# A change to a kernel

A Trainium2 kernel in raw Bass. Each change is traced through the code before it is run; then its result is given, and at the end why.

## The inputs

From the reference program:

~~~python
kernel_name = 'mk_gnn_ffn_d4_gnn_r16_9f5d5f'
~~~

The reference program's inputs, by name, type and shape:

~~~text
x: float32 [625, 768]
src: int32 [10000]
dst: int32 [10000]
edge_type_3: int32 [10000]
node_type_3: int32 [625]
L0_gnn_t: float32 []
L0_gnn_W1: float32 [768, 1536]
L0_gnn_b1: float32 [1536]
L0_gnn_bn_gamma: float32 [1536]
L0_gnn_bn_beta: float32 [1536]
L0_gnn_bn_mean: float32 [1536]
L0_gnn_bn_var: float32 [1536]
L0_gnn_W2: float32 [1536, 768]
L0_gnn_b2: float32 [768]
L0_ffn_gate_w: float32 [8, 768]
L0_ffn_w1: float32 [8, 768, 192]
L0_ffn_b1: float32 [8, 192]
L0_ffn_w2: float32 [8, 192, 768]
L0_ffn_b2: float32 [8, 768]
L1_gnn_W1: float32 [768, 768]
L1_gnn_b1: float32 [768]
L1_gnn_W2: float32 [768, 768]
L1_gnn_b2: float32 [768]
L1_ffn_router_w: float32 [8, 768]
L1_ffn_w1: float32 [8, 128, 768]
L1_ffn_w2: float32 [8, 768, 128]
L2_gnn_W1: float32 [1024, 768]
L2_gnn_att_src1: float32 [8, 128]
L2_gnn_att_dst1: float32 [8, 128]
L2_gnn_b1: float32 [1024]
L2_gnn_W2: float32 [768, 1024]
L2_gnn_att_src2: float32 [1, 768]
L2_gnn_att_dst2: float32 [1, 768]
L2_gnn_b2: float32 [768]
L2_ffn_slot_params: float32 [768, 8, 4]
L2_ffn_scale: float32 []
L2_ffn_W_down: float32 [8, 768, 96]
L2_ffn_b_down: float32 [8, 96]
L2_ffn_W_up: float32 [8, 96, 768]
L2_ffn_b_up: float32 [8, 768]
L3_gnn_node_emb: float32 [3, 128]
L3_gnn_w_rel1: float32 [3, 896, 896]
L3_gnn_w_root1: float32 [896, 896]
L3_gnn_b1: float32 [896]
L3_gnn_w_rel2: float32 [3, 896, 768]
L3_gnn_w_root2: float32 [896, 768]
L3_gnn_b2: float32 [768]
L3_gnn_w_rel3: float32 [3, 768, 768]
L3_gnn_w_root3: float32 [768, 768]
L3_gnn_b3: float32 [768]
L3_ffn_gate_w: float32 [8, 768]
L3_ffn_w1: float32 [8, 768, 192]
L3_ffn_b1: float32 [8, 192]
L3_ffn_w2: float32 [8, 192, 768]
L3_ffn_b2: float32 [8, 768]
~~~

## The kernel

This version passes the check below. Parts that the changes do not touch are left out, as marked.

~~~python
import numpy as np
import concourse.bass as bass
import concourse.mybir as mybir
from concourse.alu_op_type import AluOpType as ALU
from contextlib import ExitStack
f32, f32r = mybir.dt.float32, mybir.dt.float32r
bf16, i16, i32, u32 = mybir.dt.bfloat16, mybir.dt.int16, mybir.dt.int32, mybir.dt.uint32
ACT = mybir.ActivationFunctionType
AX = mybir.AxisListType
P = 128
NODES, D = 625, 768
NT, TN = 5, 125
NP = NODES + 1
CH = [(0, 314), (314, 312)]
KD = D // P
EDGES = 10000
ET = EDGES // TN
HALF = NP // 2
FRACTION = 2.0 ** -12
SPAN = 16
SPANS = ET // SPAN
assert SPAN * SPANS == ET and SPAN * TN < 2048
ROUNDER = 1.5 * 2.0 ** 23
TYPE_DIM = 128
D1 = D + TYPE_DIM
K1 = D1 // P
RELS = 3
EXPERTS = 8
HEADS, HEAD_DIM = 8, 128
SLOTS = 32
# ... lines 31 to 37 stand in the diff
UP_UNITS = dict(g0=12, f0=12, f1=8, f3=12)
# ... lines 39 to 53 left out
FIRST_UNIT, at = {}, 0
for kind, key in SEQ_A + SEQ_B + SEQ_C:
# ... lines 56 to 60 left out
COLS, at = {}, 0
# ... lines 62 to 67 left out
def plan_groups():
    groups = []
    where = {}
    def add(label, idx, sem, value):
        where[label, idx] = len(groups)
        groups.append((sem, value))
    def several(label, n, sem, first=0, per=1):
# ... lines 75 to 95 left out
    def rows(c):
        for i in range(2):
            add("g2p_asT", 2 * c + i, "g2p_asT_read", 2 * c + i + 1)
        for i in range(4):
# ... lines 100 to 115 stand in the diff
    several("g0_xT", 2 * NT, "g0_xT_copied")
# ... lines 117 to 139 left out
    attention_groups("g2p", HEADS)
# ... lines 141 to 157 left out
    for key, k in (("g3a", K1), ("g3b", K1), ("g3c", KD)):
# ... lines 159 to 168 left out
def families():
    table = {}
    def family(kind, totals):
        base = 0
        for layer, total in totals:
            table[layer + "_" + kind] = (kind, base)
            base += total
    def each(layers, total):
        return [(s, total) for s in layers.split()]
# ... lines 178 to 181 left out
        for layer in "f0_x f1_x g2_x f2_x g3a_h g3b_h g3c_h f3_x".split():
# ... lines 183 to 186 left out
    family("T_pad", each("g0_x f0_x f1_x g2_x f2_x g3a_h g3b_h g3c_h f3_x", 2))
    for layer in "g0_x f0_x f1_x g2_x f2_x g3a_h g3b_h g3c_h f3_x".split():
# ... lines 189 to 195 stand in the diff
    family("bias_full", [("g0", 16), ("f0", 64), ("g1", 16), ("g1b", 16), ("g2", 16), ("f2", 16), ("g3a", 16),
                         ("g3b", 16), ("g3c", 16), ("f3", 64)])
# ... lines 198 to 201 left out
    for kind in ("rounded", "whole", "counted"):
        family(kind, each("A R0 R1", SPANS * NT))
    family("whole_added", each("A R0 R1", (SPANS - 1) * NT))
# ... lines 205 to 211 stand in the diff
        family(kind, [("g2p", n * HEADS), ("g2q", n)])
    family("asT_read", [("g2p", 8), ("g2q", 2)])
# ... lines 214 to 217 left out
def network(nc, x_in, edges_in, wa, wb, wc, cols_in, bias_in, rows_in, att_in, scalars_in, w_down_in,
            w_up_in, emb_in, types_in, out):
    ctx = ExitStack()
    with ctx:
        sems = {}
        def S(event):
            name = FAMILY.get(event, (event, 0))[0]
            if name not in sems:
                sems[name] = ctx.enter_context(nc.semaphore(name))
            return sems[name]
        def E(event, count):
            return S(event), count + FAMILY.get(event, (event, 0))[1]
# ... lines 230 to 241 left out
        def at_(name, shape, dt, off):
            return nc.alloc_sbuf_tensor_at(name, shape, dt, offset=off)
# ... lines 244 to 246 left out
        XT = region(2 * up32(K1 * NP * 4) + 64)
        HT = region(2 * 12 * NP * 4)
        NM = region(2 * NT * D1 * 4)
        xt_lo_off = XT + up32(K1 * NP * 4)
# ... lines 251 to 253 left out
        nm_hi = at_("nm_hi", [TN, NT, D1], f32r, NM)
        nm_lo = at_("nm_lo", [TN, NT, D1], f32r, NM + NT * D1 * 4)
        xn = at_("xn", [TN, NT, D], f32, HT)
        e_hi = at_("e_hi", [TN, NT, D], f32r, HT + 15360)
        e_lo = at_("e_lo", [TN, NT, D], f32r, HT + 30720)
        acc = at_("acc", [TN, NT, D1], f32, HT)
        rel = at_("rel", [TN, RELS, NT, NP], f32r, HT + 17920)
# ... lines 261 to 267 left out
        HD = HEAD_DIM + 2
        h1 = at_("h1", [TN, NT, HEADS, HD], f32, NM)
# ... lines 270 to 273 left out
        prob = [at_(f"prob{i}", [TN, NT, NP], f32, XT + i * up32(NT * NP * 4)) for i in range(2)]
        uB = [at_(f"uB{i}", [TN, 2, NP], f32, XT + 2 * up32(NT * NP * 4) + i * up32(2 * NP * 4)) for i in range(2)]
# ... lines 276 to 278 left out
        sp_hi = at_("sp_hi", [P, KD, SLOTS], f32r, XT + up32(KD * NP * 4))
        sp_lo = at_("sp_lo", [P, KD, SLOTS], f32r, xt_lo_off + up32(KD * NP * 4))
        adj = new("adj", [TN, NT, NP], f32r)
# ... lines 282 to 311 left out
        sp_tmp = at_("sp_tmp", [P, KD, SLOTS], f32, tmp_off)
        used_small = [0]
        def sm(n):
            a = used_small[0]
            used_small[0] += n
            assert used_small[0] <= SMALL
            return small[:, a:a + n]
        stats, moments, rstd = sm(NT * 12), sm(NT * 2), sm(NT)
        t_col, slot_scale, tiny, rounder, unrounder = (sm(1) for _ in range(5))
        dinv, rel_inv = sm(NT), sm(RELS * NT)
        peak, peak_all = sm(8), sm(2)
        bn_s, bn_b = sm(12), sm(12)
        iota8, rel_index = sm(8), sm(1)
        logit8, prob8, hot8, top8, idx8f = (sm(NT * 8) for _ in range(5))
# ... lines 326 to 332 stand in the diff
        asT = at_("asT", [2, NP], f32, gat_small)
        uT = at_("uT", [HEADS, NP], f32, gat_small + up32(NP * 4))
        vT = at_("vT", [HEADS, NP], f32, gat_small + 2 * up32(NP * 4))
        assert gat_small + 3 * up32(NP * 4) <= NM + 2 * NT * D1 * 4
        head_sel = at_("head_sel", [HEADS, HEADS, P], f32, ht_lo_off + 8 * NP * 4)
        uv = at_("uv", [TN, 2, NT, 8], f32, ht_lo_off + 8 * NP * 4 + 4096)
        asB = at_("asB", [TN, 2, NP], f32, tmp_off)
        mean = at_("mean", [TN, 2, NT, HEAD_DIM], f32, tmp_off)
# ... lines 341 to 347 left out
        def f2_new(name, shape):
            off = f2s[0]
            f2s[0] += up32(int(np.prod(shape[1:])) * 4)
            assert f2s[0] <= NM + 2 * NT * D1 * 4
            return at_(name, shape, f32, off)
# ... lines 353 to 355 left out
        logitsT, combineT = f2_new("logitsT", [SLOTS, NP]), f2_new("combineT", [SLOTS, NP])
        tildeT = f2_new("tildeT", [P, KD, SLOTS])
# ... lines 358 to 370 stand in the diff
        whole_parts = {"A": at_("whole_parts_A", [TN, NT, HALF], f32, HT + 52224),
                       "R": at_("whole_parts_R", [TN, NT, HALF], f32, xt_lo_off)}
# ... lines 373 to 377 left out
        def bank(label, i):
            return banks[WHERE[label, i] % 8]
        def col(name, i=None):
            a, b = COLS[name]
            return cols[:, a:b] if i is None else cols[:, a + i:a + i + 1]
        def await_group(engine, label, i):
            engine.wait_ge(*E("group_closed", WHERE[label, i] + 1))
        def f(ap):
            return ap.bitcast(f32)
# ... lines 387 to 501 left out
        def _(act):
            done = [0]
            def link(ins):
                done[0] += 1
                ins.then_inc(S("act_step"), 1)
                act.wait_ge(*E("act_step", done[0]))
# ... lines 508 to 514 left out
            def root_of_variance(s):
                act.wait_ge(*E(s + "_var", 1))
                act.activation(rstd[0:TN], rstd[0:TN], ACT.Sqrt).then_inc(S(s + "_std"), 1)
            def xT_high(label, k):
                for i in range(2 * NT):
                    n, (a, b) = i // 2, ((0, 4), (4, k))[i % 2]
                    await_group(act, label, i)
# ... lines 522 to 530 stand in the diff
                    ft, (c0, cn) = i // 2, CH[i % 2]
# ... lines 532 to 573 left out
            def expert_layer(s, tiles, func, biased):
                root_of_variance(s)
                xT_high(s + "_xT", KD)
                for c, (c0, cn) in enumerate(CH):
                    await_group(act, s + "_routerT", c)
                    act.activation(router_T[:, c0:c0 + cn], bank(s + "_routerT", c)[0:EXPERTS, 0:cn], ACT.Copy
                                   ).then_inc(S(s + "_routerT_read"), 1)
                act.wait_ge(*E(s + "_shifted", 1))
                act.activation(prob8[0:TN], prob8[0:TN], ACT.Exp).then_inc(S(s + "_exp"), 1)
                hidden(s, tiles, func, (lambda m: dict(bias=col(s + "_b1", m))) if biased else (lambda m: {}),
                       s + "_weighted")
# ... lines 585 to 617 left out
            for i in range(2 * NT):
                n, (a, b) = i // 2, ((0, 4), (4, KD))[i % 2]
                await_group(act, "g0_xT", i)
                act.activation(xT_full[:, a:b, n * TN:(n + 1) * TN],
                               bank("g0_xT", i)[:, 0:(b - a) * TN].rearrange("p (k n) -> p k n", n=TN),
                               ACT.Copy).then_inc(S("g0_xT_copied"), 1)
# ... lines 624 to 637 left out
            act.activation(dinv[0:TN], dinv[0:TN], ACT.Sqrt).then_inc(S("g1_dinv"), 1)
# ... lines 639 to 642 left out
            expert_layer("f0", 12, ACT.Gelu, True)
# ... lines 644 to 650 stand in the diff
            for i in range(2 * NT):
# ... lines 652 to 671 left out
            def attention(layer, heads):
                act.wait_ge(*E(layer + "_max_done", NT * heads))
                def head_out(h):
                    for i, (a, b) in enumerate(((0, 4), (4, NT))):
# ... lines 676 to 678 left out
                        act.activation(head_T[:, a * TN:b * TN], bank("g2p_outT", 2 * h + i)[:, 0:(b - a) * TN],
# ... lines 680 to 702 stand in the diff
            act.wait_ge(*E("g2p_scores", 8 * 2 * NT))
            act.dma_start(att[:, :, 0:D], att_in[2:4, 0:D].unsqueeze(0).to_broadcast([TN, 2, D])
                          ).then_inc(S("g2q_att_full"), 16)
            for i in range(2 * NT):
                n, c = i % NT, i // NT
                await_group(act, "g2b", i)
                act.activation(h2[:, n, c * 384:(c + 1) * 384], bank("g2b", i)[0:TN, 0:384], ACT.Copy
# ... lines 710 to 719 stand in the diff
            xT_high("f2_xT", KD)
# ... lines 721 to 731 left out
            fill_bias("g3a_bias_full", 4, D1)
# ... lines 733 to 746 stand in the diff
                    act.wait_ge(*E("g3a_acc", 2 * NT))
# ... lines 748 to 755 left out
        def _(dve):
            done = [0]
            def link(ins):
                done[0] += 1
                ins.then_inc(S("dve_step"), 1)
                dve.wait_ge(*E("dve_step", done[0]))
# ... lines 762 to 768 stand in the diff
                            last = node_stats(n, c)
                    link(last)
                for n in range(NT):
                    last = dve.bn_aggr(moments[0:TN, 2 * n:2 * n + 2], stats[0:TN, 12 * n:12 * n + 12])
                link(last)
                TS(rstd[0:TN], moments[0:TN].rearrange("p (n k) -> p n k", k=2)[:, :, 1], LN_EPS, None, ALU.add
# ... lines 775 to 780 stand in the diff
            def add_bias(s, n_cols=D):
# ... lines 782 to 788 left out
            def xT_low_half(label, k):
                clear_pad(label + "_pad")
                for i in range(2 * NT):
# ... lines 792 to 794 left out
                    TT(xT_lo[:, a:b, at], bank(label, i)[:, 0:(b - a) * TN].rearrange("p (k n) -> p k n", n=TN),
                       f(xT_hi[:, a:b, at]), ALU.subtract).then_inc(S(label + "_low"), 1)
            def nodes_low(width, src, high, low):
                for n in range(NT):
# ... lines 799 to 805 stand in the diff
                TT(dst_place[:], dst_place[:], edge[:, 1], ALU.add).then_inc(S("dst_split"), 1)
                TS(dst_adds[:], dst_adds[:], FRACTION - 1.0, 1.0, ALU.mult, ALU.add).then_inc(S("dst_split"), 1)
                dve.wait_ge(*E("dst_split", 3 * (sweeps[0][0] != "A") + 3))
                def hot(label, source, t, k):
                    TS(src_hot[:, k], iota[:, 0:NODES], source[:, bass.ds(t, 1)], None, ALU.is_equal
                       ).then_inc(S(label + "_hot"), 1)
                    TS(dst_hot[:, k], iota[:, 0:HALF + 1], dst_place[:, bass.ds(t, 1)], dst_adds[:, bass.ds(t, 1)],
                       ALU.is_equal, ALU.mult).then_inc(S(label + "_hot"), 1)
                def settle(label, target, span):
                    for s in range(NT):
                        i = span * NT + s
                        dve.wait_ge(*E(label + "_rounded", i + 1))
                        if span and (i >= NT + 4 or label == "R1"):
                            dve.wait_ge(*E(label + "_fraction_added", max(0, min(i - NT - 3, (SPANS - 2) * NT))))
                            if i - 4 >= (SPANS - 1) * NT:
                                dve.wait_ge(*E(label + "_fraction_summed", i - 3 - (SPANS - 1) * NT))
                        dst = fraction_parts[:, i % 4] if span else target[:, s, HALF:NP]
                        STT(dst, rounded[:, i % 2], -ROUNDER, bank(label, i)[0:TN, 0:HALF],
                            ALU.add, ALU.subtract).then_inc(S(label + "_counted"), 1)
# ... lines 825 to 829 left out
                for n, (label, source, target, span) in enumerate(spans):
                    first, used = span * SPAN, span * (SPAN - 1)
                    for t in range(OSLOTS):
                        if n:
                            before, last = spans[n - 1][0], spans[n - 1][3]
                            if t < OSLOTS - 1:
                                dve.wait_ge(*E(before + "_hot_used", last * (SPAN - 1) + SPAN - OSLOTS + t + 1))
                            else:
                                await_group(dve, before, last * NT + NT - 1)
                        hot(label, source, first + t, t)
# ... lines 840 to 845 stand in the diff
                            hot(label, source, q * OSLOTS + (first + k), k)
# ... lines 847 to 854 left out
            def add_to_nodes(s, label, factor=None, between=None):
                for i in range(2 * NT):
# ... lines 857 to 861 left out
                    else:
                        STT(x[:, n, at], bank(label, i)[0:TN, 0:384], factor[0:TN, n:n + 1], x[:, n, at],
                            ALU.mult, ALU.add).then_inc(S(s + "_x"), 1)
# ... lines 865 to 952 left out
            def expert_layer(s, tiles, measured=True):
                layer_norm(s, lambda n: xn[:, n], measured)
                dve.memset(cpad[:], 0.0).then_inc(S(s + "_cpad_clear"), 1)
                dve.memset(f(cT_hi[:, NODES:NP]), 0.0).then_inc(S(s + "_cT_pad"), 1)
                dve.memset(f(cT_lo[:, NODES:NP]), 0.0).then_inc(S(s + "_cT_pad"), 1)
                xT_low_half(s + "_xT", KD)
                route(s)
                hidden_low(s, tiles, True)
                add_to_nodes(s, s + "_down")
# ... lines 962 to 1007 left out
            for j in range(2 * KD + 1):
                if j < 2 * KD:
                    (c0, cn), ft = CH[j % 2], j // 2
                    at, T, R = slice(c0, c0 + cn), tmp[:, j % 2, 0:cn], tmp[:, 2 + j % 2, 0:cn]
                    dve.wait_ge(*E("g0_den_read", j + 1))
                    link(dve.reciprocal(R, R))
                    TT(T, bank("g0_num", j)[:, 0:cn], R, ALU.mult).then_inc(S("g0_num_read"), 1)
# ... lines 1015 to 1026 left out
            dve.reciprocal(dinv[0:TN], dinv[0:TN]).then_inc(S("g1_deg_ready"), 1)
            for s in range(NT):
                at = slice(s * TN, (s + 1) * TN)
                TT(adj[:, s, at], f(adj[:, s, at]), ident[0:TN, 0:TN], ALU.add).then_inc(S("self_loops"), 1)
            dve.wait_ge(*E("g0_residual", 2 * NT))
            dve.memset(bias8[:], 0.0).then_inc(S("f0_rows_clear"), 1)
# ... lines 1033 to 1043 stand in the diff
            messages_low("g1a", "g1a_agg", KD)
            dve.wait_ge(*E("g1b_bias_full", 16))
            for i in range(2 * NT + 1):
                if i < 2 * NT:
# ... lines 1048 to 1050 left out
                    STT(xn[:, n, at], bank("g1a", i)[0:TN, 0:384], dinv[0:TN, n:n + 1], bias[:, at],
                        ALU.mult, ALU.add).then_inc(S("g1a_read"), 1)
# ... lines 1053 to 1055 left out
                if i >= 1:
# ... lines 1057 to 1059 left out
                    TT(nm_lo[:, n, at], xn[:, n, at], f(nm_hi[:, n, at]), ALU.subtract).then_inc(S("g1b_nodes_low"), 1)
            messages_low("g1b", "g1b_agg", KD)
            await_group(dve, "g1b_agg", 2 * KD - 1)
            for s in range(NT):
                at = slice(s * TN, (s + 1) * TN)
                TT(adj[:, s, at], f(adj[:, s, at]), ident[0:TN, 0:TN], ALU.subtract).then_inc(S("no_self_loops"), 1)
# ... lines 1066 to 1075 left out
            dve.tensor_copy(head_sel[:], ident[0:8, 0:8].unsqueeze(2).to_broadcast([8, 8, P])).then_inc(S("head_sel"), 1)
# ... lines 1077 to 1118 left out
            def attention(layer, heads):
                dve.memset(uT[:, NODES:NP], 0.0).then_inc(S(layer + "_pads"), 1)
                dve.memset(vT[:, NODES:NP], 0.0).then_inc(S(layer + "_pads"), 1)
                TS(a_src5[0:TN], a_src[0:TN], 0.2, None, ALU.mult)
                dve.wait_ge(*E(layer + "_max_done", NT * heads))
# ... lines 1124 to 1130 left out
                for i in range(4):
                    dst, (a, b) = (uT, vT)[i // 2], ((0, 4), (4, NT))[i % 2]
                    await_group(dve, layer + "_uvT", i)
# ... lines 1134 to 1172 stand in the diff
            link(dve.memset(a_dst[0:TN], 0.0))
# ... lines 1174 to 1190 left out
            dve.wait_ge(*E("g2q_scores", 2))
# ... lines 1192 to 1197 stand in the diff
                    if i % 2 == 0:
                        link(TS(sum8[0:TN, n:n + 1], bank("g2q_agg", i)[0:TN, 384:385], 1e-16, None, ALU.add))
# ... lines 1200 to 1225 stand in the diff
                    dve.wait_ge(*E("f2_squared", n))
                dve.tensor_tensor_reduce(f2_junk[:], xn[:, n], xn[:, n], 1.0, 0.0, ALU.mult, ALU.add,
# ... lines 1228 to 1231 left out
            for n in range(NT):
                TS(xn[:, n], xn[:, n], sum8[0:TN, n:n + 1], None, ALU.mult).then_inc(S("f2_unit"), 1)
            for i in range(2 * NT):
# ... lines 1235 to 1237 left out
                TT(xT_lo[:, a:b, at], bank("f2_xT", i)[:, 0:(b - a) * TN].rearrange("p (k n) -> p k n", n=TN),
                   f(xT_hi[:, a:b, at]), ALU.subtract).then_inc(S("f2_xT_low"), 1)
# ... lines 1240 to 1283 left out
            TS(type_hot[:], node_type_i[:], rel_index[0:RELS], None, ALU.is_equal).then_inc(S("type_hot"), 1)
            for n in range(NT):
                await_group(dve, "g3_emb", n)
                dve.tensor_copy(acc[:, n, D:D1], bank("g3_emb", n)[0:TN, 0:TYPE_DIM]).then_inc(S("g3_emb_low"), 1)
# ... lines 1288 to 1292 left out
            for r in range(RELS - 1):
                last = TT(rel_source[:, r], rel_source[:, r], src_plus[:], ALU.mult)
            link(last)
# ... lines 1296 to 1312 stand in the diff
                    n, (a, b) = i // 2, ((0, 4), (4, k))[i % 2]
                    at = slice(n * TN, (n + 1) * TN)
# ... lines 1315 to 1320 stand in the diff
                    at = slice(c * width, (c + 1) * width)
                    await_group(dve, key + "_root", i)
                    TT(acc[:, n, at], bank(key + "_root", i)[0:TN, 0:width], bias[:, at], ALU.add
                       ).then_inc(S(key + "_acc"), 1)
                for r in range(RELS):
# ... lines 1326 to 1333 left out
                    dve.wait_ge(*E(key + "_acc", 2 * NT * (r + 1)))
                    for i in range(2 * NT):
                        n, c = i % NT, i // NT
                        at = slice(c * width, (c + 1) * width)
                        await_group(dve, f"{key}_rel{r}", i)
# ... lines 1339 to 1357 stand in the diff
                g = WHERE[label, i]
                if g >= 8:
                    pe.wait_ge(*E(*GROUPS[g - 8]))
                return banks[g % 8]
            closed = [0]
            def close(ins, label, i):
                assert WHERE[label, i] == closed[0], (label, i)
                closed[0] += 1
                ins.then_inc(S("group_closed"), 1)
            def three(dst, l_hi, l_lo, r_hi, r_lo, start, stop):
# ... lines 1368 to 1378 stand in the diff
                                            ident[0:TN, 0:TN])
                    close(last, label, i)
# ... lines 1381 to 1461 left out
            def expert_layer(s, tiles, gate):
# ... lines 1463 to 1580 left out
            pe.wait_ge(*E("head_sel", 1))
# ... lines 1582 to 1589 left out
            def attention(layer, heads, product):
                pe.wait_ge(*E(layer + "_uv", 2))
                for i in range(4):
# ... lines 1593 to 1595 left out
                        last = pe.transpose(dst[0:8, (n - a) * TN:(n - a + 1) * TN], uv[:, i // 2, n], ident[0:TN, 0:TN])
# ... lines 1597 to 1624 stand in the diff
                    close(last, "g2p_outT", 2 * h + i)
# ... lines 1626 to 1642 left out
            pe.wait_ge(*E("slots_split", 1))
# ... lines 1644 to 1703 left out
            for n in range(NT):
                dst = open_bank("g3_emb", n)
                close(pe.matmul(dst[0:TN, 0:TYPE_DIM], type_hot[:, n * TN:(n + 1) * TN], emb[:], start=True, stop=True),
                      "g3_emb", n)
# ... lines 1708 to 1714 stand in the diff
                pe.wait_ge(*E(key + "_nodes_low", NT))
                for r in range(RELS):
                    if key == "g3a":
                        if r == 0:
                            pe.wait_ge(*E("last_relation", NT))
# ... lines 1720 to 1748 left out
    for key, n in feeds.items():
# ... lines 1750 to 1791 left out
~~~

## The check

Each version is built for the chip and then run in the instruction-level simulator with its race detector on. The run must end, and the outputs must be finite and agree with the reference within bounds. A version can fail by a data race, a semaphore race, a deadlock, NaN or inf, wrong values, a read of memory that it has not written, or a refusal by the build. The simulator fills memory that was never written with NaN and refuses most reads of bytes that still belong to an earlier tile.

## Change 1, to the kernel above

~~~diff
--- before.py
+++ after.py
@@ -31,7 +31,7 @@
 SLOT_H = 96
 UNIT, UNIT_WIDE = 768, 896
 RING = 3
-SMALL = 592
+SMALL = 608
 EXPERT_LAG = 5
 LN_EPS = 1e-5
 FAR = -2.0 ** 100
@@ -100,16 +100,19 @@
             add("g2p_asB", 4 * c + i, "g2p_asB_read", 4 * c + i + 1)
     def attention_groups(layer, heads):
         several(layer + "_uvT", 4, layer + "_uvT_read")
+        def broadcast(h):
+            for i in range(4):
+                add(layer + "_uvB", 4 * h + i, layer + "_uvB_read", 4 * h + i + 1)
+        broadcast(0)
         for h in range(heads + 2):
-            if h < heads:
-                for i in range(4):
-                    add(layer + "_uvB", 4 * h + i, layer + "_uvB_read", 4 * h + i + 1)
+            if layer == "g2p" and 1 <= h <= heads:
+                for i in range(2):
+                    add("g2p_agg", 2 * (h - 1) + i, "g2p_mean", 2 * (h - 1) + i + 1)
+            if h + 1 < heads:
+                broadcast(h + 1)
             if layer == "g2p" and h >= 2:
                 for i in range(2):
                     add("g2p_outT", 2 * (h - 2) + i, "g2p_relu", 2 * (h - 2) + i + 1)
-            if layer == "g2p" and 1 <= h <= heads:
-                for n in range(NT):
-                    add("g2p_agg", NT * (h - 1) + n, "g2p_mean", NT * (h - 1) + n + 1)
     add("g0_maxT", 0, "g0_max_read", 1)
     add("g0_maxB", 0, "g0_maxB_read", 1)
     sweep("A")
@@ -189,7 +192,7 @@
         table[layer + "T_pad"] = table.pop(layer + "_T_pad")
     family("activated", [("g0", 24), ("f0", 24), ("f1", 16), ("f3", 24)])
     family("weighted", [("f0", 24), ("f1", 16), ("f3", 24)])
-    family("x", each("g0 f0 g1 f1 g2 f2", 2 * NT) + [("g3", NT), ("f3", 2 * NT)])
+    family("x", each("g0 f0 g1 f1 g2 f2 g3 f3", 2 * NT))
     for kind, n in (("routed", 1), ("routerT_read", 2), ("shifted", 1), ("exp", 1), ("probs", 1), ("combine", 1), ("cT_pad", 2), ("cT_high", NT),
                     ("combineT", NT), ("cpad_clear", 1)):
         family(kind, each("f0 f1 f3", n))
@@ -205,7 +208,7 @@
     family("fraction_added", each("A R0 R1", (SPANS - 2) * NT))
     family("fraction_summed", each("A R0 R1", NT))
     family("counts_ready", each("A R0 R1", NT))
-    family("nodes", each("g3b g3c", NT))
+    family("nodes", each("g3b g3c", 2 * NT))
     family("acc", each("g3a g3b g3c", 2 * NT * FEEDS))
     for kind, n in (("asB_read", 2), ("max_done", NT), ("uvB_read", 4), ("shift", NT), ("leaky", NT), ("powers", 1),
                     ("prob", 1)):
@@ -326,7 +329,7 @@
         sum8, run8 = sm(NT), sm(8)
         sel8 = sm(SLOTS)
         a_src, a_dst, a_src5, a_max = (sm(NT * 8) for _ in range(4))
-        no_edge = sm(NT)
+        no_edge, slot_sum = sm(NT), sm(KD * 4)
         a_part = sm(NT * 4)
         idx8 = new("idx8", [P, NT * 8], u32)
         emb = at_("emb", [RELS, TYPE_DIM], f32, tmp_off + 3200)
@@ -358,13 +361,13 @@
         slot_hidden = f2_new("slot_hidden", [SLOT_H, EXPERTS, 4])
         hidden_diag = f2_new("hidden_diag", [SLOT_H, EXPERTS * 36])
         slot_out = f2_new("slot_out", [SLOTS, D])
-        slot_sum, col_peak, col_sum = f2_new("slot_sum", [P, KD * 4]), f2_new("col_peak", [TN, NT]), f2_new("col_sum", [TN, NT])
+        col_peak, col_sum = f2_new("col_peak", [TN, NT]), f2_new("col_sum", [TN, NT])
         row_peak, row_sum = f2_new("row_peak", [SLOTS, 1]), f2_new("row_sum", [SLOTS, 1])
         f2_junk = f2_new("f2_junk", [TN, D])
         node_type_i = at_("node_type_i", [RELS, NODES], i32, tmp_off)
-        types = at_("types", [TN, ET], f32, NM)
-        src_plus = at_("src_plus", [TN, ET], f32, NM + 320)
-        rel_source = at_("rel_source", [TN, RELS - 1, ET], f32, NM + 640)
+        types = at_("types", [TN, ET], f32, xt_lo_off + 6400)
+        src_plus = at_("src_plus", [TN, ET], f32, xt_lo_off + 6400 + 320)
+        rel_source = at_("rel_source", [TN, RELS - 1, ET], f32, xt_lo_off + 6400 + 640)
         rounded = at_("rounded", [TN, 2, HALF], f32, tmp_off)
         fraction_parts = at_("fraction_parts", [TN, 4, HALF], f32, tmp_off + up32(2 * HALF * 4))
         assert up32(2 * HALF * 4) + 4 * HALF * 4 <= TSLOTS * CH[0][1] * 4
@@ -522,9 +525,9 @@
                     act.activation(xT_hi[:, a:b, n * TN:(n + 1) * TN],
                                    bank(label, i)[:, 0:(b - a) * TN].rearrange("p (k n) -> p k n", n=TN),
                                    ACT.Copy).then_inc(S(label + "_high"), 1)
-            def nodes_high(full, width, src, high):
+            def nodes_high(full, width, src, high, before=0):
                 for n in range(NT):
-                    act.wait_ge(*E(full, n + 1))
+                    act.wait_ge(*E(full, before + n + 1))
                     act.activation(nm_hi[:, n, 0:width], src[:, n, 0:width], ACT.Copy).then_inc(S(high), 1)
             def messages_high(key, label, k, first=0):
                 for i in range(2 * k):
@@ -644,7 +647,7 @@
             act.wait_ge(*E("f0_x", 2 * NT))
             fill_bias("g1_bias_full", 2, D)
             root_of_variance("g1")
-            nodes_high("g1_scaled_nodes", D, xn, "g1_nodes_high")
+            nodes_high("g1_xn", D, xn, "g1_nodes_high")
             act.wait_ge(*E("g1_bias_used", 1))
             fill_bias("g1b_bias_full", 1, D)
             messages_high("g1a", "g1a_agg", KD)
@@ -680,23 +683,26 @@
                                        ACT.Relu, bias=col("g2_b1", h)).then_inc(S("g2p_relu"), 1)
                     act.wait_ge(*E("g2p_relu", 2 * h + 2))
                     act.activation(hT_hi[:, h, 0:NODES], head_T[:], ACT.Copy).then_inc(S("g2p_high"), 1)
+                def logit_parts(h):
+                    for i in range(4):
+                        c0, cn = CH[i % 2]
+                        await_group(act, layer + "_uvB", 4 * h + i)
+                        act.activation(uB[h % 2][:, i // 2, c0:c0 + cn], bank(layer + "_uvB", 4 * h + i)[0:TN, 0:cn],
+                                       ACT.Copy).then_inc(S(layer + "_uvB_read"), 1)
+                logit_parts(0)
                 for h in range(heads + 2):
-                    if h < heads:
-                        for i in range(4):
-                            c0, cn = CH[i % 2]
-                            await_group(act, layer + "_uvB", 4 * h + i)
-                            act.activation(uB[h % 2][:, i // 2, c0:c0 + cn], bank(layer + "_uvB", 4 * h + i)[0:TN, 0:cn],
-                                           ACT.Copy).then_inc(S(layer + "_uvB_read"), 1)
                     if 1 <= h <= heads:
                         act.wait_ge(*E(layer + "_leaky", NT * h))
                         act.activation(prob[(h - 1) % 2][:], prob[(h - 1) % 2][:], ACT.Exp).then_inc(S(layer + "_powers"), 1)
                     if h < heads:
                         act.wait_ge(*E(layer + "_uvB_read", 4 * h + 4))
                         if h >= 2:
-                            await_group(act, "g2p_agg", NT * (h - 2) + NT - 1)
+                            await_group(act, "g2p_agg", 2 * (h - 2) + 1)
                         for s in range(NT):
                             act.activation(prob[h % 2][:, s], uB[h % 2][:, 0], ACT.Identity,
                                            bias=a_src[0:TN, 8 * s + h:8 * s + h + 1]).then_inc(S(layer + "_shift"), 1)
+                    if h + 1 < heads:
+                        logit_parts(h + 1)
                     if layer == "g2p" and h >= 2:
                         head_out(h - 2)
             attention("g2p", HEADS)
@@ -710,10 +716,10 @@
                                ).then_inc(S("g2_h2"), 1)
             rows_broadcast("g2q", 0, 1)
             attention("g2q", 1)
+            act.wait_ge(*E("slots_squared", 1))
+            act.activation(slot_sum, slot_sum, ACT.Sqrt).then_inc(S("slots_norm"), 1)
             act.wait_ge(*E("g2_bias_used", 1))
             act.dma_start(bias8[0:8, :], rows_in[8:16, :]).then_inc(S("f2_bias_full"), 16)
-            act.wait_ge(*E("slots_squared", 1))
-            act.activation(slot_sum[:], slot_sum[:], ACT.Sqrt).then_inc(S("slots_norm"), 1)
             root_of_variance("f2")
             act.wait_ge(*E("f2_squared", NT))
             act.activation(sum8[0:TN], sum8[0:TN], ACT.Sqrt).then_inc(S("f2_norm"), 1)
@@ -733,14 +739,16 @@
             act.dma_start(node_type_i[:], types_in.to_broadcast([RELS, NODES])).then_inc(S("types_loaded"), 16)
             act.dma_start(emb[:], emb_in).then_inc(S("emb_loaded"), 16)
             root_of_variance("g3")
+            nodes_high("g3_emb_low", D1, acc, "g3a_nodes_high")
             for r in range(RELS - 1):
                 for span in range(SPANS):
                     counts(f"R{r}", rel[:, r], span)
                 second_half(f"R{r}", rel[:, r])
             for key, k, full, prev in (("g3a", K1, "g3_emb_low", None), ("g3b", K1, "g3b_nodes", "g3a"),
                                        ("g3c", KD, "g3c_nodes", "g3b")):
-                nodes_high(full, k * P, acc, key + "_nodes_high")
                 xT_high(key + "_hT", k)
+                if key != "g3a":
+                    nodes_high(full, k * P, acc, key + "_nodes_high", NT)
                 for r in range(RELS):
                     messages_high(key, f"{key}_agg{r}", k)
                 if key == "g3a":
@@ -762,7 +770,7 @@
             TT, TS, STT = dve.tensor_tensor, dve.tensor_scalar, dve.scalar_tensor_tensor
             def node_stats(n, c):
                 return dve.bn_stats(stats[0:TN, 12 * n + 6 * c:12 * n + 6 * c + 6], x[:, n, c * 384:(c + 1) * 384])
-            def layer_norm(s, dst, measured=False):
+            def layer_norm(s, dst, measured=False, factor=None):
                 if not measured:
                     for n in range(NT):
                         for c in range(2):
@@ -775,6 +783,8 @@
                    ).then_inc(S(s + "_var"), 1)
                 dve.wait_ge(*E(s + "_std", 1))
                 link(dve.reciprocal(rstd[0:TN], rstd[0:TN]))
+                if factor is not None:
+                    link(TT(rstd[0:TN], rstd[0:TN], factor[0:TN], ALU.mult))
                 for n in range(NT):
                     TS(dst(n), x[:, n], moments[0:TN, 2 * n:2 * n + 1], rstd[0:TN, n:n + 1], ALU.subtract, ALU.mult
                        ).then_inc(S(s + "_xn"), 1)
@@ -799,7 +809,7 @@
                     dve.wait_ge(*E(high, n + 1))
                     TT(nm_lo[:, n, 0:width], src[:, n, 0:width], f(nm_hi[:, n, 0:width]), ALU.subtract
                        ).then_inc(S(low), 1)
-            def one_hots(sweeps):
+            def one_hots(sweeps, behind=None):
                 link(TS(dst_adds[:], edge[:, 1], float(HALF), None, ALU.is_ge))
                 TS(dst_place[:], dst_adds[:], -float(HALF), None, ALU.mult).then_inc(S("dst_split"), 1)
                 dve.wait_ge(*E("dst_split", 3 * (sweeps[0][0] != "A") + 1))
@@ -840,6 +850,8 @@
                     if n:
                         before, _, its_target, last = spans[n - 1]
                         settle(before, its_target, last)
+                        if behind:
+                            behind(n)
                     with dve.Fori(1, SPAN // OSLOTS) as q:
                         for k in range(OSLOTS):
                             dve.wait_ge(*E(label + "_hot_used", q * OSLOTS + (k - OSLOTS + 1 + used)))
@@ -1033,11 +1045,8 @@
             hidden_low("g0", 12, False)
             add_to_nodes("g0", "g0d")
             expert_layer("f0", 12)
-            layer_norm("g1", lambda n: xn[:, n], True)
             dve.wait_ge(*E("g1_dinv", 1))
-            for n in range(NT):
-                dve.wait_ge(*E("g1_xn", n + 1))
-                TS(xn[:, n], xn[:, n], dinv[0:TN, n:n + 1], None, ALU.mult).then_inc(S("g1_scaled_nodes"), 1)
+            layer_norm("g1", lambda n: xn[:, n], True, dinv)
             nodes_low(D, xn, "g1_nodes_high", "g1_nodes_low")
             dve.wait_ge(*E("g1_bias_full", 16))
             add_bias("g1")
@@ -1134,39 +1143,42 @@
                     dve.tensor_copy(dst[:, a * TN:b * TN], bank(layer + "_uvT", i)[0:8, 0:(b - a) * TN]
                                     ).then_inc(S(layer + "_uvT_read"), 1)
                 def head_mean(h):
+                    parts = ((0, 3), (3, NT))
                     total = prob8[0:TN, NT * h:NT * h + NT]
-                    for n in range(NT):
-                        i = NT * h + n
-                        await_group(dve, "g2p_agg", i)
-                        TS(total[:, n:n + 1], bank("g2p_agg", i)[0:TN, HEAD_DIM:HEAD_DIM + 1], 1e-16, None, ALU.add
-                           ).then_inc(S("g2p_sum"), 1)
-                    dve.wait_ge(*E("g2p_sum", NT * (h + 1)))
+                    def sums(i):
+                        a, b = parts[i]
+                        return bank("g2p_agg", 2 * h + i)[0:TN, 0:(b - a) * (HEAD_DIM + 1)].rearrange(
+                            "p (n d) -> p n d", d=HEAD_DIM + 1)
+                    for i, (a, b) in enumerate(parts):
+                        await_group(dve, "g2p_agg", 2 * h + i)
+                        TS(total[:, a:b], sums(i)[:, :, HEAD_DIM], 1e-16, None, ALU.add).then_inc(S("g2p_sum"), 1)
+                    dve.wait_ge(*E("g2p_sum", 2 * h + 2))
                     link(dve.reciprocal(total, total))
                     if h >= 2:
                         await_group(dve, "g2p_outT", 2 * (h - 2) + 1)
-                    for n in range(NT):
-                        i = NT * h + n
-                        TS(mean[:, h % 2, n], bank("g2p_agg", i)[0:TN, 0:HEAD_DIM], total[:, n:n + 1], None, ALU.mult
+                    for i, (a, b) in enumerate(parts):
+                        TT(mean[:, h % 2, a:b], sums(i)[:, :, 0:HEAD_DIM],
+                           total[:, a:b].unsqueeze(2).to_broadcast([TN, b - a, HEAD_DIM]), ALU.mult
                            ).then_inc(S("g2p_mean"), 1)
                 def head_low(h):
                     dve.wait_ge(*E("g2p_high", h + 1))
                     TT(hT_lo[:, h, 0:NODES], head_T[:], f(hT_hi[:, h, 0:NODES]), ALU.subtract).then_inc(S("g2p_low"), 1)
-                for h in range(heads + 2):
+                for h in range(heads + 3):
                     if 1 <= h <= heads:
                         pr = prob[(h - 1) % 2]
                         dve.wait_ge(*E(layer + "_powers", h))
                         STT(pr[:].rearrange("p n j -> p (n j)"), pr[:].rearrange("p n j -> p (n j)"), 3.0,
                             f(adj[:]).rearrange("p n j -> p (n j)"), ALU.min, ALU.mult).then_inc(S(layer + "_prob"), 1)
+                    if layer == "g2p" and 2 <= h < heads + 2:
+                        head_mean(h - 2)
+                    if layer == "g2p" and h >= 3:
+                        head_low(h - 3)
                     if h < heads:
                         pr = prob[h % 2]
                         for s in range(NT):
                             dve.wait_ge(*E(layer + "_shift", NT * h + s + 1))
                             STT(pr[:, s], uB[h % 2][:, 1], a_src5[0:TN, 8 * s + h:8 * s + h + 1], pr[:, s],
                                 ALU.add, ALU.max).then_inc(S(layer + "_leaky"), 1)
-                    if layer == "g2p" and 1 <= h <= heads:
-                        head_mean(h - 1)
-                    if layer == "g2p" and h >= 2:
-                        head_low(h - 2)
             attention("g2p", HEADS)
             dve.wait_ge(*E("g2q_att_full", 16))
             dve.memset(a_src[0:TN], 0.0)
@@ -1192,6 +1204,23 @@
             read_source_rows("g2q", 0)
             greatest_scores("g2q", 0)
             attention("g2q", 1)
+            def kp(t):
+                return t.rearrange("d (k p) -> d k p", k=KD)
+            slots = col("slots").rearrange("d (k n p) -> d k n p", k=KD, n=EXPERTS)
+            link(TT(sp_tmp[:], col("slots").rearrange("d (k s) -> d k s", k=KD),
+                    col("slots").rearrange("d (k s) -> d k s", k=KD), ALU.mult))
+            dve.tensor_reduce(kp(slot_sum), sp_tmp[:].rearrange("d k (n p) -> d k p n", n=EXPERTS), AX.X, ALU.add
+                              ).then_inc(S("slots_squared"), 1)
+            dve.wait_ge(*E("slots_norm", 1))
+            link(TS(slot_sum, slot_sum, 1e-6, None, ALU.add))
+            link(dve.reciprocal(slot_sum, slot_sum))
+            for n in range(EXPERTS):
+                last = TT(sp_tmp[:].rearrange("d k (n p) -> d k n p", n=EXPERTS)[:, :, n], slots[:, :, n],
+                          kp(slot_sum), ALU.mult)
+            link(last)
+            link(TS(sp_tmp[:], sp_tmp[:], slot_scale, None, ALU.mult))
+            link(dve.tensor_copy(sp_hi[:], sp_tmp[:]))
+            TT(sp_lo[:], sp_tmp[:], f(sp_hi[:]), ALU.subtract).then_inc(S("slots_split"), 1)
             for n in range(NT):
                 for i, at, cn in ((2 * n, slice(384, D), 384), (2 * n + 1, slice(0, 384), 384)):
                     await_group(dve, "g2q_agg", i)
@@ -1200,26 +1229,12 @@
                         link(dve.reciprocal(sum8[0:TN, n:n + 1], sum8[0:TN, n:n + 1]))
                     STT(x[:, n, at], bank("g2q_agg", i)[0:TN, 0:cn], sum8[0:TN, n:n + 1], x[:, n, at],
                         ALU.mult, ALU.add).then_inc(S("g2_x"), 1)
-            dve.wait_ge(*E("g2_x", 2 * NT))
-            def kp(t):
-                return t.rearrange("d (k p) -> d k p", k=KD)
-            slots = col("slots").rearrange("d (k n p) -> d k n p", k=KD, n=EXPERTS)
-            link(TT(sp_tmp[:], col("slots").rearrange("d (k s) -> d k s", k=KD),
-                    col("slots").rearrange("d (k s) -> d k s", k=KD), ALU.mult))
-            dve.tensor_reduce(kp(slot_sum[:]), sp_tmp[:].rearrange("d k (n p) -> d k p n", n=EXPERTS), AX.X, ALU.add
-                              ).then_inc(S("slots_squared"), 1)
-            dve.wait_ge(*E("slots_norm", 1))
-            link(TS(slot_sum[:], slot_sum[:], 1e-6, None, ALU.add))
-            link(dve.reciprocal(slot_sum[:], slot_sum[:]))
-            for n in range(EXPERTS):
-                last = TT(sp_tmp[:].rearrange("d k (n p) -> d k n p", n=EXPERTS)[:, :, n], slots[:, :, n],
-                          kp(slot_sum[:]), ALU.mult)
+                dve.wait_ge(*E("g2_x", 2 * n + 2))
+                node_stats(n, 0)
+                last = node_stats(n, 1)
             link(last)
-            link(TS(sp_tmp[:], sp_tmp[:], slot_scale, None, ALU.mult))
-            link(dve.tensor_copy(sp_hi[:], sp_tmp[:]))
-            TT(sp_lo[:], sp_tmp[:], f(sp_hi[:]), ALU.subtract).then_inc(S("slots_split"), 1)
             clear_pad("f2_xT_pad")
-            layer_norm("f2", lambda n: xn[:, n])
+            layer_norm("f2", lambda n: xn[:, n], True)
             dve.wait_ge(*E("f2_xn", NT))
             for n in range(NT):
                 if n:
@@ -1296,17 +1311,11 @@
             for r in range(RELS - 1):
                 last = TS(rel_source[:, r], rel_source[:, r], -1.0, None, ALU.add)
             link(last)
-            one_hots([(f"R{r}", rel_source[:, r], rel[:, r]) for r in range(RELS - 1)])
-            for s in range(NT):
-                dve.wait_ge(*E("R0_whole_added", (SPANS - 1) * NT))
-                dve.wait_ge(*E("R0_counts_ready", NT))
-                TT(rel[:, 2, s], f(adj[:, s]), f(rel[:, 0, s]), ALU.subtract).then_inc(S("others"), 1)
-            for s in range(NT):
-                dve.wait_ge(*E("R1_whole_added", (SPANS - 1) * NT))
-                dve.wait_ge(*E("R1_counts_ready", s + 1))
-                dve.wait_ge(*E("others", s + 1))
-                TT(rel[:, 2, s], f(rel[:, 2, s]), f(rel[:, 1, s]), ALU.subtract).then_inc(S("last_relation"), 1)
-            nodes_low(D1, acc, "g3a_nodes_high", "g3a_nodes_low")
+            def low_nodes(n):
+                if n <= NT:
+                    dve.wait_ge(*E("g3a_nodes_high", n))
+                    TT(nm_lo[:, n - 1], acc[:, n - 1], f(nm_hi[:, n - 1]), ALU.subtract).then_inc(S("g3a_nodes_low"), 1)
+            one_hots([(f"R{r}", rel_source[:, r], rel[:, r]) for r in range(RELS - 1)], low_nodes)
             for key, k, width in (("g3a", K1, 448), ("g3b", K1, 384), ("g3c", KD, 384)):
                 clear_pad(key + "_hT_pad")
                 for i in range(2 * NT):
@@ -1315,6 +1324,18 @@
                     dve.wait_ge(*E(key + "_hT_high", i + 1))
                     TT(xT_lo[:, a:b, at], bank(key + "_hT", i)[:, 0:(b - a) * TN].rearrange("p (k n) -> p k n", n=TN),
                        f(xT_hi[:, a:b, at]), ALU.subtract).then_inc(S(key + "_hT_low"), 1)
+                if key == "g3a":
+                    for s in range(NT):
+                        dve.wait_ge(*E("R0_whole_added", (SPANS - 1) * NT))
+                        dve.wait_ge(*E("R0_counts_ready", NT))
+                        TT(rel[:, 2, s], f(adj[:, s]), f(rel[:, 0, s]), ALU.subtract).then_inc(S("others"), 1)
+                    for s in range(NT):
+                        dve.wait_ge(*E("R1_whole_added", (SPANS - 1) * NT))
+                        dve.wait_ge(*E("R1_counts_ready", s + 1))
+                        dve.wait_ge(*E("others", s + 1))
+                        TT(rel[:, 2, s], f(rel[:, 2, s]), f(rel[:, 1, s]), ALU.subtract).then_inc(S("last_relation"), 1)
+                else:
+                    nodes_low(k * P, acc, key + "_nodes_high", key + "_nodes_low")
                 dve.wait_ge(*E(key + "_bias_full", 16))
                 for i in range(2 * NT):
                     n, c = i % NT, i // NT
@@ -1339,19 +1360,20 @@
                         STT(acc[:, n, at], bank(f"{key}_rel{r}", i)[0:TN, 0:width],
                             rel_inv[0:TN, r * NT + n:r * NT + n + 1], acc[:, n, at], ALU.mult, ALU.add
                             ).then_inc(S(key + "_acc"), 1)
-                dve.wait_ge(*E(key + "_acc", 2 * NT * (RELS + 1)))
-                if key != "g3c":
-                    out_key, out_k = ("g3b", K1) if key == "g3a" else ("g3c", KD)
-                    for n in range(NT):
-                        TS(acc[:, n, 0:2 * width], acc[:, n, 0:2 * width], 0.0, None, ALU.max
-                           ).then_inc(S(out_key + "_nodes"), 1)
-                    nodes_low(2 * width, acc, out_key + "_nodes_high", out_key + "_nodes_low")
-                else:
-                    for n in range(NT):
-                        STT(x[:, n], acc[:, n, 0:D], 0.0, x[:, n], ALU.max, ALU.add).then_inc(S("g3_x"), 1)
-                    dve.wait_ge(*E("g3_x", NT))
+                        if r == RELS - 1:
+                            dve.wait_ge(*E(key + "_acc", 2 * NT * (r + 1) + i + 1))
+                            if key != "g3c":
+                                TS(acc[:, n, at], acc[:, n, at], 0.0, None, ALU.max
+                                   ).then_inc(S({"g3a": "g3b", "g3b": "g3c"}[key] + "_nodes"), 1)
+                            else:
+                                STT(x[:, n, at], acc[:, n, at], 0.0, x[:, n, at], ALU.max, ALU.add
+                                    ).then_inc(S("g3_x"), 1)
+                                dve.wait_ge(*E("g3_x", i + 1))
+                                last = node_stats(n, c)
+                                if i == 2 * NT - 1:
+                                    link(last)
             dve.memset(bias8[:], 0.0).then_inc(S("f3_rows_clear"), 1)
-            expert_layer("f3", 12, False)
+            expert_layer("f3", 12)
         @block.tensor
         def _(pe):
             def open_bank(label, i):
@@ -1368,11 +1390,11 @@
                 pe.matmul(dst, l_hi, r_hi, start=start, stop=False)
                 pe.matmul(dst, l_hi, r_lo, start=False, stop=False)
                 return pe.matmul(dst, l_lo, r_hi, start=False, stop=stop)
-            def transposes(label, src, k, ready):
+            def transposes(label, src, k, ready, before=0):
                 for i in range(2 * NT):
                     n, (a, b) = i // 2, ((0, 4), (4, k))[i % 2]
                     if i % 2 == 0:
-                        pe.wait_ge(*E(ready, n + 1))
+                        pe.wait_ge(*E(ready, before + n + 1))
                     dst = open_bank(label, i)
                     for j in range(a, b):
                         last = pe.transpose(dst[:, (j - a) * TN:(j - a + 1) * TN], src[:, n, j * P:(j + 1) * P],
@@ -1597,28 +1619,33 @@
                     close(last, layer + "_uvT", i)
                 pe.wait_ge(*E(layer + "_pads", 2))
                 pe.wait_ge(*E(layer + "_uvT_read", 4))
+                def broadcast(h):
+                    for i in range(4):
+                        c0, cn = CH[i % 2]
+                        dst = open_bank(layer + "_uvB", 4 * h + i)
+                        close(pe.matmul(dst[0:TN, 0:cn], head_sel[:, h, 0:TN], (uT, vT)[i // 2][:, c0:c0 + cn],
+                                        start=True, stop=True), layer + "_uvB", 4 * h + i)
+                broadcast(0)
                 for h in range(heads + 2):
-                    if h < heads:
-                        for i in range(4):
-                            c0, cn = CH[i % 2]
-                            dst = open_bank(layer + "_uvB", 4 * h + i)
-                            close(pe.matmul(dst[0:TN, 0:cn], head_sel[:, h, 0:TN], (uT, vT)[i // 2][:, c0:c0 + cn],
-                                            start=True, stop=True), layer + "_uvB", 4 * h + i)
+                    if 1 <= h <= heads:
+                        product(h - 1)
+                    if h + 1 < heads:
+                        broadcast(h + 1)
                     if heads > 1 and h >= 2:
                         turn_head(h - 2)
-                    if 1 <= h <= heads:
-                        product(h - 1)
             def head_product(h):
                 pe.wait_ge(*E("g2p_prob", h + 1))
-                for n in range(NT):
-                    dst = open_bank("g2p_agg", NT * h + n)
-                    for s in range(NT):
-                        last = pe.matmul(dst[0:TN, 0:HEAD_DIM + 1], prob[h % 2][:, s, n * TN:(n + 1) * TN],
-                                         h1[:, s, h, 0:HEAD_DIM + 1], start=s == 0, stop=s == NT - 1)
-                    close(last, "g2p_agg", NT * h + n)
+                for i, (a, b) in enumerate(((0, 3), (3, NT))):
+                    dst = open_bank("g2p_agg", 2 * h + i)
+                    for n in range(a, b):
+                        at = (n - a) * (HEAD_DIM + 1)
+                        for s in range(NT):
+                            last = pe.matmul(dst[0:TN, at:at + HEAD_DIM + 1], prob[h % 2][:, s, n * TN:(n + 1) * TN],
+                                             h1[:, s, h, 0:HEAD_DIM + 1], start=s == 0, stop=s == NT - 1)
+                    close(last, "g2p_agg", 2 * h + i)
             def turn_head(h):
                 for i, (a, b) in enumerate(((0, 4), (4, NT))):
-                    pe.wait_ge(*E("g2p_mean", NT * h + b))
+                    pe.wait_ge(*E("g2p_mean", 2 * h + 2))
                     dst = open_bank("g2p_outT", 2 * h + i)
                     for n in range(a, b):
                         last = pe.transpose(dst[:, (n - a) * TN:(n - a + 1) * TN], mean[:, h % 2, n], ident[0:TN, 0:TN])
@@ -1708,7 +1735,7 @@
             for r in range(RELS - 1):
                 count_edges(f"R{r}")
             for key, k, ready in (("g3a", K1, "g3_emb_low"), ("g3b", K1, "g3b_nodes"), ("g3c", KD, "g3c_nodes")):
-                transposes(key + "_hT", acc, k, ready)
+                transposes(key + "_hT", acc, k, ready, 0 if key == "g3a" else NT)
                 pe.wait_ge(*E(key + "_hT_pad", 2))
                 pe.wait_ge(*E(key + "_hT_low", 2 * NT))
                 down(key, key + "_root", xT_hi, xT_lo, lambda k: None)
~~~

### Trace

1. Hunks in order.
- SMALL 592→608.
- Groups: `g2p_agg` becomes 2 per head (was 5), and `uvB` is issued one head ahead.
- Families: `g3_x` and `g3b/g3c_nodes` grow to 2*NT.
- `slot_sum` moves from an f2 tile to `small`. `types`, `src_plus`, `rel_source` move from NM to `xt_lo_off + 6400`.
- ACT: `nodes_high` gains `before`; g1 waits `g1_xn`; attention is reordered; the slot sqrt moves earlier; g3a `nodes_high` goes before the counts.
- DVE: `layer_norm` gains `factor`; `one_hots` gains `behind`; `head_mean` uses two banks; the slot block moves before the g2q eviction; stats are inlined; the `last_relation` block moves behind the g3a hT split; relu moves into the relation loop.
- PE: new attention order, packed products, `transposes` with `before`.

2. SMALL. Printed `sm` calls: 75+5+20+10+24+9+200 = 343, then 13+32+160+5+20 = 573. Adding 24 gives 597, under 608. Later unseen `sm` calls cannot be counted.

3. Group order. h=0 adds B0, B1; h=1 adds agg0, B2; h=2 adds agg1, B3, outT0; PE opens product(h-1), broadcast(h+1), turn_head(h-2) in that same order. A middle trip has 2+4+2 = 8 groups, so each reuses the bank of its own kind. At h=8 agg7 follows B7's groups 2 and 3; at h=9 outT7 follows agg6. The assertion in `close` is met.

4. Can attention deadlock? PE trip h needs `g2p_prob` h and, for the bank, `g2p_mean` 2(h-2)+2 at most. DVE trip h issues prob(h-1), mean(h-2), low(h-3), then leaky(h). mean(h-2) needs agg(h-2), closed in PE trip h-1; low(h-3) needs ACT's `head_out(h-3)` from trip h-1. For h=2, B3 waits for mean(0), which DVE issues in trip 2 after prob(1). The last low(7) is at h=10 of `range(heads + 3)`. No cycle.

5. Is `uB[(h+1)%2]` overwritten early? `logit_parts(h+1)` comes after ACT's wait for `leaky` NT*h, so head h-1 is finished with that half. `prob[h%2]` is rewritten after agg group 2(h-2)+1. Both ordered.

6. Packed product: 3*129 = 387 fp32 columns, inside a 512-column bank. Each node's five matmuls finish before the next `start`. The Trainium skill's PSUM page says `first_mm` clears bits, not data, so finished columns stay. `head_mean` reads one PSUM operand and one SBUF broadcast; `g2p_sum` 2h+2 matches two increments per head.

7. Slot block against live g2q data. up32(NT*NP*4) = 12544, so prob0 covers XT+0..12520 and prob1 12544..25064. `sp_hi` is XT+15040..15808, inside prob1. `sp_lo` is XT+17536+15040 = 32576..33344, inside uB1 (30112..35120). g2q has one head and uses prob0 and uB0 only; head 7's readers closed before. `slot_sum` is out of NM. ACT's sqrt waits for `slots_squared`, issued ahead of the DVE wait. Sound.

8. Inline stats: `g2_x` 2n+2 precedes the statistics of node n, and `link(last)` precedes `bn_aggr`. For g3, `g3_x` i+1 precedes `node_stats(n, c)`, and the last trip i=9 links. g1: `link(TT(rstd..., factor...))` sits between the reciprocal and its use, and `g1_dinv` is waited for first.

9. Relu in the loop: root gives 10 `acc` increments, relations 10 each, so r=2 waits 30+i+1. Order is c-major, so `nodes` NT+n+1 means both halves of node n are done; `before=NT` agrees on ACT and PE.

10. g3a `nodes_high` now fills NM during the edge counts. `types` to `rel_source` now lie at xt_lo+6400..7680, past `whole_parts["R"]` at 0..6260 (5*313*4). `behind(n)` runs n=1..9 and writes nodes 0..4 once. Placement of the one-hot buffers is left out, as is the wait of the `types` load.

11. What ordered the xT_lo reuse after the counts? `whole_parts["R"]` starts at `xt_lo_off`, the base by which the low half of xT is laid out. Before, DVE after `one_hots` ran `dve.wait_ge(*E("R1_whole_added", (SPANS - 1) * NT))` and `R1_counts_ready`, and only then reached `clear_pad(key + "_hT_pad")`. Now those waits are inside `if key == "g3a":`, behind both `clear_pad` and the xT_lo subtractions.

12. Which bytes? `xT_low_half` calls the same `clear_pad`, and the pad event counts 2, as for a high and a low half; its body is left out. A pad of column 625 in rows of 626 floats is at bytes 2500 and 5004 for k=0 and 1. Both are in `whole_parts["R"]`: float 625 is slot 1's last, float 1251 is slot 3's last.

13. Does an earlier wait cover it? The end of `one_hots` must settle the last R1 span, i=20..24. `settle` waits `rounded` i+1, `fraction_added` at most 15, and `fraction_summed` i-23, which reaches only 1 at i=24. None of them is `whole_added`. With 20 whole additions for spans 1 to 4, those of the last span use the five slots, and DVE waits on them as another engine's work. Slots 1 and 3 may still be unread when the pad memset issues.

14. Could ACT cover it? The xT_lo subtractions wait for `g3a_hT_high`, which ACT issues after `second_half("R1", ...)`; that may cover them, but its body is left out. The pad memset waits for no hT event in the printed lines. DVE and the adding engine are unsynchronized without a semaphore, as the Trainium skill's architecture page says of engines in general.

15. Weighing. Attention, packing, slot move and relu close. The fault left is the pad write into `whole_parts["R"]` ahead of the moved `R1_whole_added` wait: a race between DVE and whichever engine adds the whole parts. The unseen bodies of `clear_pad` and the tail of `one_hots` are the doubt. The forecast is a data race reported at the g3a pad clear.

Verdict before the run: it fails with a data race (chance of passing: 39 in 100).

### Result

The version failed with a data race.

~~~text
RaceCondition: Single-core race (core 0)
WRITE(xT_lo_51) without proper synchronization with prior op READ(whole_parts_R_138) which is Pool instruction #340, but this WRITE is only synchronized with Pool instructions through #338.
Prior Instruction I-703 :  PL TensorTensor wait:S[whole_added]>=52 out=[dt.float32r@rel_60_set+3756:[[9390, 125], [1, 313]]] in=[dt.float32@rel_60_set+3756:[[9390, 125], [1, 313]], dt.float32@whole_parts_R_138_set+313:[[1565, 125], [1, 313]]] op=AluOpType.add  update:S[whole_added]++1
Current Instruction I-6182 : DVE Memset out=[dt.float32@xT_lo_51_set+625:[[4382, 128], [626, 7]]] mode=Const constant=0  update:S[T_pad]++1
~~~

## Trying a fix

Step 11 found it. The current `Memset` on `xT_lo_51` starts at float 625 and raises `T_pad`; the prior Pool `TensorTensor` reads `whole_parts_R_138` from float 313, slot 1, whose last float is 625. DVE knows Pool only through #338. The moved `R1_whole_added` wait must precede `clear_pad`.

~~~diff
--- before.py
+++ after.py
@@ -1318,4 +1318,6 @@
             one_hots([(f"R{r}", rel_source[:, r], rel[:, r]) for r in range(RELS - 1)], low_nodes)
             for key, k, width in (("g3a", K1, 448), ("g3b", K1, 384), ("g3c", KD, 384)):
+                if key == "g3a":
+                    dve.wait_ge(*E("R1_whole_added", (SPANS - 1) * NT))
                 clear_pad(key + "_hT_pad")
                 for i in range(2 * NT):
~~~

The wait for 20 R1 additions covers every Pool read of `whole_parts["R"]` before both the pad clear and the low-half writes. The kernel before the change waited for the same count at this point, before any g3a hT work, so a deadlock is unlikely. The moved `last_relation` block keeps its own waits. The risk is a second fault in parts that the first stopped the run from reaching: relu per half, statistics, or `types` beside `xT_lo`. Chance of passing: 80 in 100.

The patched version failed with a data race.

~~~text
RaceCondition: Single-core race (core 0)
WRITE(acc_59) without proper synchronization with prior op READ(acc_59) which is DVE instruction #1848, but this WRITE is only synchronized with DVE instructions through #1847.
Prior Instruction I-6465 : DVE TensorTensor wait:S[nodes_high]>=21 out=[dt.float32r@nm_lo_55_set:[[4480, 125], [1, 896]]] in=[dt.float32@acc_59_set:[[4480, 125], [1, 896]], dt.float32@nm_hi_54_set:[[4480, 125], [1, 896]]] op=AluOpType.subtract  update:S[nodes_low]++1
Current Instruction I-6476 : DVE TensorTensor wait:S[group_closed]>=632 out=[dt.float32@acc_59_set:[[4480, 125], [1, 384]]] in=[dt.float32@bank7_set:[[512, 125], [1, 384]], dt.float32@bias_81_set:[[896, 125], [1, 384]]] op=AluOpType.add  update:S[acc]++1
~~~

### A second try, on top of the first

The first fault is gone; another one that it hid now shows. The prior `TensorTensor` is a `nodes_low` subtraction of a later g3 layer: it reads `acc` and raises `nodes_low`. The current one is the `_root` addition of `bias`, which overwrites the first 384 columns of `acc`, while DVE is known only through #1847 and the reader is #1848. The new `else:` branch puts `nodes_low(k * P, ...)` behind the `_hT_low` subtractions. Formerly it came before them, so PE's wait for `_hT_low`, and `group_closed` after it, also covered those reads. Now nothing does. A repair must order the reads before the additions. A wait for NT `_nodes_low` increments in that branch serves g3b and g3c alike; g3a subtracts inside `one_hots`, still ahead of its `_hT_low`.

~~~diff
--- before.py
+++ after.py
@@ -1339,4 +1339,5 @@
                 else:
                     nodes_low(k * P, acc, key + "_nodes_high", key + "_nodes_low")
+                    dve.wait_ge(*E(key + "_nodes_low", NT))
                 dve.wait_ge(*E(key + "_bias_full", 16))
                 for i in range(2 * NT):
~~~

`nodes_low` issues exactly NT increments per layer on DVE, and DVE issues all of them before this wait, so the count is reached and no cycle arises. All five reads of `acc` then end before the first root addition, in g3b and in g3c. The relu, `g3_x` and statistics lines carry their own waits. What remains is a fault in f3 or in unseen g3 bodies that no run has reached yet. Chance of passing: 85 in 100.

The patched version passed the check.

The run confirms that the two waits together pass the check; the patched version was not run on a chip. The patch cures both faults: each wait puts the earlier reads ahead of the write that reuses their bytes. In g3b and g3c it gives up starting a root addition on one node of `acc` while the low subtraction of another is open. The first wait was run alone and let the second fault show; the second was not run alone.

## Why change 1 failed

The deciding rule is the Trainium skill's: engines run in parallel and are ordered only by semaphores. The passing kernel waited for all of R1's whole additions before the loop, so every Pool read of `whole_parts["R"]` came ahead of `clear_pad`.

A chip would be exposed too: a late add would read zero instead of a count. The wrong value itself was not run.

The second fault lies within one engine and rests on what the check demands: issue order alone does not clear a read before a later write on the same engine. No run shows that a chip would get a wrong value from it. A wait on the reader's increment, or on a later one that implies it, or an explicit drain has to stand between them.

The trace in hindsight. Steps 11 to 13 decided it and hold. Step 12 rested on the unseen `clear_pad` body for the pad column, and step 13's account of the end of `one_hots` rested on left-out lines; the message bears both out. Step 14's doubt about the pad memset closes: it comes with no covering wait, and the adding engine is Pool. Slot 3, also suspected, is not in the message.

Step 15 is wrong where it names one fault as the one left. The trace did not follow `nodes_low` for g3b and g3c to its new place behind the low-half subtractions, where the path that had ordered its reads of `acc` before the root additions no longer reached. The second run showed that.

To carry over. When a wait is moved down past other instructions, check every instruction it passes for writes into memory that aliases what the awaited engine still reads or writes, pad clears included, and for reads of what that engine still writes. When a read is moved down, check that the increments which used to show it finished still come after it.
